# A change to a kernel

A Trainium2 kernel in raw Bass. Each change is traced through the code before it is run; then its result is given, and at the end why.

## The inputs

From the reference program:

~~~python
kernel_name = 'mk_seq_postln_d2_jaxref_r8_9ca7a5'
~~~

The reference program's inputs, by name, type and shape:

~~~text
L0_attn_x: float32 [8, 512, 128]
L0_attn_w_qkv: float32 [384, 128]
L0_attn_w_out: float32 [128, 128]
L0_attn_gamma: float32 [128]
L0_attn_beta: float32 [128]
L0_ffn_keys: float32 [16, 128]
L0_ffn_w1: float32 [16, 512, 128]
L0_ffn_b1: float32 [16, 512]
L0_ffn_w2: float32 [16, 128, 512]
L0_ffn_b2: float32 [16, 128]
L0_ffn_rw: float32 [16, 128]
L0_ffn_rb: float32 [16]
L1_attn_W_write: float32 [128, 128]
L1_attn_W_read: float32 [128, 128]
L1_attn_decay: float32 []
L1_attn_log_alpha: float32 []
L1_ffn_Wr: float32 [128, 8]
L1_ffn_Wg: float32 [8, 128, 512]
L1_ffn_Wu: float32 [8, 128, 512]
L1_ffn_Wd: float32 [8, 512, 128]
~~~

## The kernel

This version passes the check below. Parts that the changes do not touch are left out, as marked.

~~~python
from contextlib import ExitStack
import concourse.bass as bass
from concourse import mybir
F32 = mybir.dt.float32
BF16 = mybir.dt.bfloat16
U32 = mybir.dt.uint32
I32 = mybir.dt.int32
ALU = mybir.AluOpType
ACT = mybir.ActivationFunctionType
AX = mybir.AxisListType.X
P = 128
D = 128
B, L = 8, 512
T = L // P
NT = B * T
H, HD = 16, 8
HALF = 16
G = 4
# ... lines 19 to 22 left out
VG = 4 * HD
# ... lines 24 to 26 left out
QB, KB = 32, 64
# ... lines 28 to 35 left out
REGION = B * L + TILE
# ... lines 37 to 41 left out
XW = 2 * D + 2
RING = 4
W1_AT, W2_AT = 0, E0 * HID
WG_AT = 0
WU_AT = E1 * HID
WD_AT = 2 * E1 * HID
# ... lines 48 to 54 stand in the diff
C_EVEN = C_CAUSAL + L
C_COLS = C_EVEN + 1
CB_IDENT, CB_TRI, CB_ONES, CB_BAND, CB_SEL = 0, 128, 256, 384, 896
CB_COLS = CB_SEL + H * P
def max_tiles(experts, k):
    n = (B * L * k + experts * (TILE - 1)) // TILE
    return -(-n // RING) * RING
TILES = max_tiles(E0, K0)
FIN = 4
LOOK = 2
class Chain:
    def __init__(self, eng, sem, base=0):
        self.eng, self.sem, self.base, self.n = eng, sem, base, 0
    def link(self, ins):
        ins.then_inc(self.sem, 1)
        self.n += 1
        self.eng.wait_ge(self.sem, self.base + self.n)
        return ins
# ... lines 73 to 78 left out
def bc(ap, axis, n):
    ap = ap.unsqueeze(axis)
    shape = list(ap.shape)
    shape[axis] = n
    return ap.to_broadcast(shape)
def program(nc, x_in, w_all, wq_s, wk_s, wv_t, wo_t, gamma, beta, keys_t, rw_t, rb, b1, b2,
            w_write, w_read_t, decay, log_alpha, wr, const, const_b, out):
    ctx = ExitStack()
    with ctx:
        scope = ctx
        def sb(name, shape, dt=F32):
            return scope.enter_context(nc.sbuf_tensor(name, shape, dt))
        def pb(name):
            return ctx.enter_context(nc.psum_tensor(name, [P, 512], F32))
        def sem(name):
            return ctx.enter_context(nc.semaphore(name))
# ... lines 95 to 101 stand in the diff
        ident_b = cb[:, CB_IDENT:CB_IDENT + P]
        tri = cb[:, CB_TRI:CB_TRI + P]
# ... lines 104 to 106 left out
        row_no = cf[:, C_ROW:C_ROW + 1]
        steps = cf[:, C_STEP:C_STEP + E0]
        nmat = cf[:, C_NMAT:C_NMAT + L]
        even = cf[:, C_EVEN:C_EVEN + 1]
        causal = cf[:, C_CAUSAL:C_CAUSAL + L]
# ... lines 112 to 173 left out
        wqs = sb("wqs", [P, 512])
        wks = sb("wks", [P, 512])
# ... lines 176 to 178 left out
        mv = sb("mv", [P, T, 2])
        ve = sb("ve", [P, T])
# ... lines 181 to 187 stand in the diff
        one_of = sb("one_of", [P, G * 5 * HD])
        nm = sb("nm", [P, 2, H])
# ... lines 190 to 193 left out
        prob = sb("prob", [P, G, 4 * P])
        rden = sb("rden", [P, P])
        ao_t = sb("ao_t", [P, 2, L])
# ... lines 197 to 221 left out
        pm = [sb(f"pm{e}", [P, L - e * P]) for e in range(T)]
# ... lines 223 to 234 left out
        proj = [pb("proj0"), pb("proj1")]
        xbank = pb("xbank")
        num_ps, den_ps = avbank[:, 0:P], avbank[:, 384:512]
        lg_ps = proj[1][:, 0:T * E0].rearrange("p (t e) -> p t e", t=T)
        last_rk_ps = proj[1][:, P:P + T * E0].rearrange("p (t e) -> p t e", t=T)
# ... lines 240 to 243 left out
        h_bank, y_bank = s_bank + t_bank, [avbank, proj[0]]
        v_bank, ws_bank, r_bank = avbank, t_bank + s_bank, proj[0]
        x1_ts = [x1_t, x1_tl[:, :]]
        tiles = [max_tiles(E0, K0), max_tiles(E1, K1)]
        experts = [E0, E1]
        top = [K0, K1]
# ... lines 250 to 256 stand in the diff
         y2_ready, var3_ready, rstd3_ready, x2_ready, x2_turned, x2_copied, vv_ready, vv_copied,
         ws_ready, decayed, reads_ready, y3_ready, comb_done, out_ready, yf_ready, dlog_ready, x1_spread,
# ... lines 259 to 265 stand in the diff
                "y2_ready var3_ready rstd3_ready x2_ready x2_turned x2_copied vv_ready vv_copied "
                "ws_ready decayed reads_ready y3_ready comb_done out_ready yf_ready dlog_ready x1_spread "
# ... lines 268 to 286 left out
        x_tiles = x_in.rearrange("b (t p) d -> p (b t) d", p=P)
        def value_at(par, w):
# ... lines 289 to 294 stand in the diff
        def experts_of(eng, n, first, count):
            which = {nc.tensor: mybir.EngineType.PE, nc.scalar: mybir.EngineType.Activation}[eng]
# ... lines 297 to 313 left out
        def over_attention(eng, body, ch=None, steps=0):
# ... lines 315 to 327 left out
        LOADS, LOADS_ACT, LOADS_LATER = 13, 4, 5
# ... lines 329 to 333 left out
        def _(sp):
            for dst, src in [(xres[:, 0:T, :], x_tiles[:, 0:T, :]), (cf[:, 0:C_NMAT], const[:, 0:C_NMAT]),
# ... lines 336 to 342 left out
                sp.dma_start(dst, src).then_inc(loaded, 16)
            for dst, src in [(xres[:, T:NT, :], x_tiles[:, T:NT, :]), (wo[:, :], wo_t), (b1_sb[:, :], b1),
                             (wr_sb[:, :], wr), (cf[:, C_NMAT:C_COLS], const[:, C_NMAT:C_COLS])]:
                sp.dma_start(dst, src).then_inc(loaded_later, 16)
            half = H // 2
            band_of = const_b[:, CB_BAND:CB_BAND + P]
            far, near = band_of[2 * QB:3 * QB, 0:HALF], band_of[QB:2 * QB, HALF:HALF + KB]
            for j in range(P // QB):
                rows = slice(QB * j, QB * j + QB)
                whole = [k for k in range(3) if (j, k) not in ((0, 0), (P // QB - 1, 2))]
                sp.dma_start(mask_s[rows, whole[0]:whole[-1] + 1, :], bc(near, 1, len(whole))).then_inc(masks_in, 16)
            last = slice(P - QB, P)
            for dst, src in [(mask_s[0:QB, 0, 0:HALF], far), (mask_s[0:QB, 0, HALF:KB], near[:, HALF:KB]),
                             (mask_s[last, 2, KB - HALF:KB], far), (mask_s[last, 2, 0:KB - HALF], near[:, 0:KB - HALF])]:
                sp.dma_start(dst, src).then_inc(masks_in, 16)
# ... lines 358 to 364 left out
            sp.dma_start(mov[H:P, :, :], bc(const_b[0:P - H, CB_IDENT:CB_IDENT + MQ], 1, 2)).then_inc(masks_in, 16)
# ... lines 366 to 380 left out
            def expert_tiles(n):
# ... lines 382 to 403 left out
                def group(g):
                    first = type(g) is int and g == 0
                    second = type(g) is int and g == 1
                    rows = rows_of(0, RING) if first else rows_of(RING * g - RING, 2 * RING)
# ... lines 408 to 416 left out
                rows = rows_of(RING * more, RING)
                for u in range(RING):
                    numbers_of(rows[u], u, None if u < 2 else RING * more + u - 1, more)
            def load_outputs(n, b):
                dst, at = (gat0, gat1)[n], b % (2, FIN)[n]
# ... lines 422 to 450 left out
        def _(pool):
            def rows_from(n):
                k_n = top[n]
                for par in range(2):
                    ins = pool.iota(x1p[:, par, :, 0:k_n, 2 * D:XW].bitcast(I32), [[P * k_n, T], [1, k_n]],
                                    base=(par - 2) * L * k_n, channel_multiplier=k_n)
                return ins
            for edge in (slice(0, HALF), slice(HALF + L, 2 * HALF + L)):
                pool.memset(kst[:, :, :, edge], 0.0)
            pool.memset(one_of[:, :].rearrange("p (g x) -> p g x", g=G)[:, :, HD:5 * HD], 0.0)
            for n in range(2):
# ... lines 462 to 472 stand in the diff
                pool.tensor_tensor(rstd[:, :], ve[:, :], nhalf, ALU.pow).then_inc(rstd_ready, 1)
            def body(b, i, par, prev, nxt, nxt2):
                for w in range(NW):
                    for g in range(G):
# ... lines 477 to 488 left out
                    if w < CPB_0:
                        pool.wait_ge(hi_done, CPB_0 * b + w + 1)
                        at = (b * CPB_0 + w) * CH
                        pool.tensor_tensor(w0_lo[:, bass.ds(at, CH)], w_raw[:, w % 2, :],
                                           w0_hi[:, bass.ds(at, CH)], ALU.subtract).then_inc(lo_done, 1)
            def paced_scatter(par, w, g, win):
                pool.wait_ge(exp_done, G * win + g + 1)
# ... lines 496 to 506 left out
            def low_rows(n, b, par):
                pool.wait_ge(x1_high, B * n + b + 1)
                pool.tensor_tensor(x1p[:, par, :, 0, D:2 * D], x1f[:, :, :],
                                   x1p[:, par, :, 0, 0:D], ALU.subtract).then_inc(x1_low, 1)
# ... lines 511 to 519 left out
            def low_weights(b, i, par, k):
                c = CPB_1 * b + k
                pool.wait_ge(hi_done, CHUNKS_0 + c + 1)
                pool.tensor_tensor(w1_lo[:, bass.ds(c * CH, CH)], w_raw[:, (par * CPB_1 + k) % 2, :],
                                   w1_hi[:, bass.ds(c * CH, CH)], ALU.subtract).then_inc(lo_done, 1)
# ... lines 525 to 541 left out
            def final_scales(b):
# ... lines 543 to 548 left out
                pool.tensor_tensor(shift[:, :], minus_mean[:, :], rstd2[:, :], ALU.mult).then_inc(scaled, 1)
# ... lines 550 to 590 left out
        def _(dve):
# ... lines 592 to 595 left out
            dve.tensor_tensor(keys2[:, :], keys_sb[:, 0, :], keys_sb[:, 0, :], ALU.mult).then_inc(keys_ready, 1)
            dve.scalar_tensor_tensor(out=g_route[:, :], in0=keys_sb[:, 0, :], scalar=2.0, in1=keys_sb[:, 1, :],
                                     op0=ALU.mult, op1=ALU.add)
            dve.wait_ge(routes_ready, 1)
            ch.link(dve.tensor_tensor(c_route[:, :], rb_sb[:, :], rt_lg[:, 0, :], ALU.subtract))
            dve.tensor_reduce(fours[:, :], ident[:, RING:P].rearrange("p (a b) -> p a b", b=RING)[:, :, 0], AX.X, ALU.add)
            dve.tensor_copy(b2t[0:E0, :], b2_raw[0:E0, :])
            ch.link(dve.tensor_copy(b2_hi[32:32 + E0, :], b2_raw[32:32 + E0, :]))
            ch.link(dve.tensor_tensor(b2t[32:32 + E0, :], b2_raw[32:32 + E0, :], b2_hi[32:32 + E0, :], ALU.subtract))
            def stats(src, st, m, v, ready):
                for t in range(T):
                    ins = dve.bn_stats(st[:, t, :], src(t))
                ch.link(ins)
# ... lines 609 to 611 left out
                ch.link(ins)
                dve.tensor_scalar(v[:, :], m[:, :, 1], EPS, None, ALU.add).then_inc(ready, 1)
            def prep_stats(b):
                stats(lambda t: xres[:, b * T + t, :], stat, mv, ve, var_ready)
            def prep_xhat(b):
                dve.wait_ge(rstd_ready, b + 1)
                dve.wait_ge(xhat_turned, b)
                for t in range(T):
# ... lines 620 to 631 stand in the diff
                                  AX.X, ALU.max, negate=True).then_inc(max_done, 1)
            def split_max(b, phase):
                dve.wait_ge(max_done, 2 * G * b + G * phase + G)
# ... lines 635 to 637 left out
                ch.link(dve.tensor_copy(nmx[:, phase, :, :, 0:H // 2], nm_of))
                dve.tensor_tensor(nmx[:, phase, :, :, H // 2:H], nm_of, nmx[:, phase, :, :, 0:H // 2],
                                  ALU.subtract).then_inc(nm_split, 1)
            def divide(win, w, par, beside=None):
# ... lines 642 to 645 left out
                ch.link(dve.reciprocal(rden[:, 0:NQ[w]], den_ps[:, 0:NQ[w]]))
                dve.tensor_tensor(ao_t[:, par, lo:hi], num_ps[:, 0:NQ[w]], rden[:, 0:NQ[w]], ALU.mult).then_inc(ao_ready, 1)
            def take_logits(n, b):
                dve.wait_ge(lg_ready[n], b + 1)
                if n == 0:
                    dve.tensor_tensor(lg[:, :, :], lg_ps, bc(c_route[:, :], 1, T), ALU.add).then_inc(logits_taken, 1)
                    dve.wait_ge(logits_taken, b + 1)
                else:
                    ch.link(dve.tensor_copy(lg[:, :, 0:E1], rt_lg[:, :, 0:E1]))
            def choose(n):
# ... lines 656 to 665 left out
                dve.tensor_tensor(dtop[:, :, 0:k_n], mx8[:, :, 0:k_n], mx8[:, :, 0:1].to_broadcast([P, T, k_n]),
                                  ALU.subtract).then_inc(d_ready[n], 1)
                ch.link(dve.tensor_copy(idf[:, :, 0:k_n], ix8[:, :, 0:k_n]))
            def mark(n):
# ... lines 670 to 673 left out
                with nc.allow_low_precision(reason="the sums are 0 or 1"):
                    dve.tensor_reduce(mk, oh.rearrange("p t k e -> p t e k"), AX.X, ALU.add).then_inc(mask_ready[n], 1)
            def take_ranks(n, b, ranks):
                e_n = experts[n]
                dve.wait_ge(rank_ready[n], b + 1)
                dve.tensor_tensor(r2[:, :, 0:e_n], ranks[:, :, 0:e_n], bc(base_e[:, 0:e_n], 1, T),
                                  ALU.add).then_inc(rank_used[n], 1)
# ... lines 681 to 700 left out
            def next_rows(n, par):
                rows = x1p[:, par, :, 0:top[n], 2 * D:XW].bitcast(I32)
                dve.tensor_scalar(rows, rows, 2 * L * top[n], None, ALU.add)
            def tile_table(n):
# ... lines 705 to 707 left out
                dve.tensor_tensor(tails[0:1, 0:e_n], cnt[0:1, 0:e_n], base_e[0:1, 0:e_n], ALU.add).then_inc(tails_ready[n], 1)
# ... lines 709 to 723 left out
                dve.scalar_tensor_tensor(out=tile_e[:, 5:6], in0=tile_e[:, 2:3], scalar=tile_e[:, 3:4],
                                         in1=cnt[:, 0:1], op0=ALU.mult, op1=ALU.add).then_inc(table_ready[n], 1)
# ... lines 726 to 729 left out
            def expert_tiles(n):
                def group(g):
                    ch = Chain(dve, tile_step[n], 2 * RING * g)
                    for u in range(RING):
# ... lines 734 to 740 left out
                        if n == 0:
                            for half in range(2):
                                c = slice(2 * half, 2 * half + 2)
                                dve.wait_ge(act_done[n], 2 * j + half + 1)
                                ch.link(dve.tensor_copy(h_hi[:, par, c, :], act_out[:, par, c, :]))
                                dve.tensor_tensor(h_lo[:, par, c, :], act_out[:, par, c, :], h_hi[:, par, c, :],
                                                  ALU.subtract).then_inc(split_done[n], 1)
                        else:
                            for c in range(NC_H):
                                dve.wait_ge(act_done[n], NC_H * j + c + 1)
                                dve.tensor_tensor(hid[:, par, c, :], act_out[:, par, c, :], h_bank[c][:, TILE:2 * TILE],
                                                  ALU.mult).then_inc(gated, 1)
                            for half in range(2):
                                c = slice(2 * half, 2 * half + 2)
                                dve.wait_ge(gated_high, 2 * j + half + 1)
                                dve.tensor_tensor(h_lo[:, par, c, :], hid[:, par, c, :], h_hi[:, par, c, :],
                                                  ALU.subtract).then_inc(split_done[n], 1)
# ... lines 758 to 787 left out
            def decay_of(b, e):
                dve.wait_ge(ws_ready, T * b + e + 1)
                dve.tensor_tensor(pm[e][:, :], ws_bank[e][:, 0:L - e * P],
                                  decay_m[:, 0:L - e * P], ALU.mult).then_inc(decayed, 1)
            def linear_body(b, i, par, prev, nxt, nxt2):
                dve.wait_ge(reads_ready, b + 1)
                dve.scalar_tensor_tensor(out=y3[:, :, :].rearrange("p t d -> p (t d)"),
                                         in0=x2w[:, :, :].rearrange("p t d -> p (t d)"), scalar=2.0,
                                         in1=r_bank[:, :], op0=ALU.mult, op1=ALU.add).then_inc(y3_ready, 1)
# ... lines 797 to 829 left out
            def final_sums(b):
# ... lines 831 to 834 left out
                for k in range(K1):
                    for t in range(T):
                        before = xres[:, b * T + t, :] if k == 0 else yf[:, par, t, :]
                        ins = dve.scalar_tensor_tensor(out=yf[:, par, t, :], in0=gat1[:, b % FIN, t, k, :],
                                                       scalar=wres[:, b * T + t, k:k + 1], in1=before,
                                                       op0=ALU.mult, op1=ALU.add)
                    if k < K1 - 1:
                        ch.link(ins)
# ... lines 843 to 847 left out
            def residual(b):
                dve.wait_ge(o_ready, b + 1)
                dve.scalar_tensor_tensor(out=y[:, :, :].rearrange("p t d -> p (t d)"),
                                         in0=xres[:, bass.ds(b * T, T), :].rearrange("p t d -> p (t d)"), scalar=2.0,
                                         in1=proj[0][:, :], op0=ALU.mult, op1=ALU.add).then_inc(y_ready, 1)
# ... lines 853 to 855 left out
            def normalise(b, i, par, kept=True):
                if kept:
                    dve.wait_ge(x1_kept, b)
                dve.wait_ge(scattered[par], 16 * T * K0 * i)
# ... lines 860 to 869 stand in the diff
                        beside = None
# ... lines 871 to 873 left out
                    if w < 2:
# ... lines 875 to 881 stand in the diff
                    if w == 1:
# ... lines 883 to 902 stand in the diff
                            take_logits(0, b - 1)
# ... lines 904 to 906 left out
                    if w == 4 and nxt:
                        for g in range(G):
# ... lines 909 to 913 left out
                    if w == 4 and not nxt:
                        weigh(0, b - 1)
                        take_ranks(0, b - 1, last_rk_ps)
# ... lines 917 to 929 stand in the diff
            max_of(0, 0, 3)
# ... lines 931 to 953 left out
            dve.tensor_tensor(decay_m[:, :], decay_m[:, :], causal, ALU.mult).then_inc(decay_ready, 1)
# ... lines 955 to 970 left out
        def _(act):
            for dst, src in [(wqs[:, :], wq_s), (wks[:, :], wk_s), (cb[:, :], const_b), (wv[:, :], wv_t)]:
                act.dma_start(dst, src).then_inc(loaded_act, 16)
            act.wait_ge(loaded, 16 * LOADS)
            def prep(b):
# ... lines 976 to 984 stand in the diff
                    ins = nc.scalar.copy(value_at(par, w),
                                         proj[1][:, w * P:w * P + P].rearrange("p (t g d) -> p t g d", t=4, g=G))
                ins.then_inc(v_copied, 1)
                act.wait_ge(v_ready, 2 * b + 2)
                nc.scalar.copy(value_at(par, 4),
                               proj[0][:, 0:P].rearrange("p (t g d) -> p t g d", t=4, g=G)).then_inc(v_copied, 1)
            def lay_max(win, w):
                act.wait_ge(nm_ready, win + 1)
                nc.scalar.copy(mov[0:H, :, 0:NQ[w]], nm_ps[:, :, 0:NQ[w]]).then_inc(nm_laid, 1)
            def probs(win, w, g):
                act.wait_ge(st_ready, G * win + g + 1)
# ... lines 996 to 998 left out
            def high_rows(n, b, i, par):
                act.wait_ge(x1_ready, B * n + b + 1)
                act.wait_ge((scattered, scattered1)[n][par], 16 * T * top[n] * i)
                nc.scalar.copy(x1p[:, par, :, 0, 0:D], x1f[:, :, :]).then_inc(x1_high, 1)
            def spread(n, b, par):
                act.wait_ge(x1_low, B * n + b + 1)
                for t in range(T):
                    ins = nc.scalar.copy(x1p[:, par, t, 1:top[n], 0:2 * D].bitcast(F32),
                                         bc(x1p[:, par, t, 0, 0:2 * D].bitcast(F32), 1, top[n] - 1))
                ins.then_inc(x1_spread, 1)
            def keep(b):
                nc.scalar.copy(xres[:, bass.ds(b * T, T), :], x1f[:, :, :]).then_inc(x1_kept, 1)
            def copy_x1(b, bank):
# ... lines 1012 to 1021 stand in the diff
                    probs(win, w, 1)
# ... lines 1023 to 1029 stand in the diff
                    if w == 4 and not nxt:
                        route(0, b - 1)
                        spread(0, b - 1, 1 - par)
                    probs(win, w, 2)
                    probs(win, w, 3)
                    if w == 4 and nxt:
# ... lines 1036 to 1062 stand in the diff
                                       w_raw[:, w % 2, :]).then_inc(hi_done, 1)
                    if w == 4 and not nxt:
# ... lines 1065 to 1068 left out
            def expert_tiles(n):
                def take_out(j, u, use):
# ... lines 1071 to 1073 left out
                    nc.scalar.copy(ysb[:, u, :, :], y_bank[u % 2][:, 0:S2 * D].rearrange("p (s d) -> p s d", s=S2)
                                   ).then_inc(y_done[n], 1)
                def group(g):
                    es = experts_of(act, n, RING * g, RING) if n == 0 else None
                    for u in range(RING):
# ... lines 1079 to 1090 left out
                        else:
# ... lines 1092 to 1099 left out
                            for half in range(2):
                                c = slice(2 * half, 2 * half + 2)
                                act.wait_ge(gated, NC_H * j + 2 * half + 2)
                                nc.scalar.copy(h_hi[:, par, c, :], hid[:, par, c, :]).then_inc(gated_high, 1)
# ... lines 1104 to 1108 left out
            def keep_x2_turned(b):
                act.wait_ge(x2_turned, b + 1)
                nc.scalar.copy(x2_t[:, 1:L + 1], proj[1][:, :]).then_inc(x2_copied, 1)
            def keep_values(b):
                act.wait_ge(vv_ready, b + 1)
                nc.scalar.copy(vv[:, :, :].rearrange("p t d -> p (t d)"), v_bank[:, :]).then_inc(vv_copied, 1)
            def linear_body(b, i, par, nxt, nxt2):
                def high_weights(k):
                    at = par * CPB_1 + k
                    act.wait_ge(raw_in[at % 2], 16 * (CHUNKS_0 // 2 + CPB_1 * i + at // 2 + 1))
                    nc.scalar.copy(w1_hi[:, bass.ds((CPB_1 * b + k) * CH, CH)],
# ... lines 1120 to 1123 left out
                nc.scalar.copy(x1_tl[:, :], xbank[:, :]).then_inc(x1_copied, 1)
# ... lines 1125 to 1137 left out
            nc.scalar.activation(dlog[:, :], dexp[:, :], ACT.Ln, bias=1.0).then_inc(dlog_ready, 1)
            act.wait_ge(wc_ready, 1)
# ... lines 1140 to 1147 stand in the diff
            over_attention(act, body)
            high_rows(0, B - 1, B // 2 - 1, 1)
            copy_x1(B - 1, proj[0])
# ... lines 1151 to 1154 left out
            act.wait_ge(loaded_later, 16 * LOADS_LATER)
# ... lines 1156 to 1171 left out
        def _(pe):
# ... lines 1173 to 1177 left out
            def turn(b):
                pe.wait_ge(xhat_ready, b + 1)
# ... lines 1180 to 1197 stand in the diff
                for g in gs:
                    at = 2 * G * b + G * phase + g
                    if not (type(at) is int and at < 2):
                        pe.wait_ge(max_done, at - 1)
                    pe.matmul(s_bank[g % 2][:, :].rearrange("p (s t k) -> p s t k", s=2, t=4), ident_b,
                              bc(mask_s[:, phase:phase + 2, :], 2, 4), start=True, stop=True)
                for s in range(2):
                    for t in range(4):
                        for j in range(P // QB):
                            q = (2 * phase + s) * P + QB * j
                            for g in gs:
                                rows, at = slice(32 * g, 32 * g + 32), 4 * KB * s + KB * t
                                ins = pe.matmul(s_bank[g % 2][QB * j:QB * j + QB, at:at + KB], qst[rows, par, t, q:q + QB],
                                                kst[rows, par, t, q:q + KB], start=False, stop=True,
                                                skip_group_check=True, tile_position=(32 * g, QB * j))
                                if (s, t, j) == (1, 3, P // QB - 1):
                                    ins.then_inc(s_ready, 1)
            def turn_max(b, w):
# ... lines 1216 to 1219 left out
                for s in range(lo // P, (hi - 1) // P + 1):
                    q0, q1 = max(lo, P * s), min(hi, P * s + P)
                    for half in range(2):
                        ins = pe.matmul(nm_ps[:, half, q0 - lo:q1 - lo], nmx[:, s // 2, s % 2, half, :],
                                        ident_b[:, q0 - P * s:q1 - P * s], start=first, stop=True, skip_group_check=True)
                        first = False
                ins.then_inc(nm_ready, 1)
            def scores_t(win, w, par, gs):
                nq, lo = NQ[w], QLO[w]
                banks = [t_bank[g % 2][:, 0:4 * nq].rearrange("p (t q) -> p t q", t=4) for g in gs]
                for g in gs:
                    if g >= 2 or not (type(win) is int and win == 0):
                        pe.wait_ge(exp_done, G * win + g - 1)
                for t in range(4):
                    for g, bank in zip(gs, banks):
                        rows = slice(32 * g, 32 * g + 32)
# ... lines 1236 to 1239 left out
                for g, bank in zip(gs, banks):
                    for t in range(4):
                        c = 4 * g + t
                        ins = pe.matmul(bank[:, t, :], lay[:, (lo - WIN[w]) // HALF, c % (H // 2), :],
                                        mov[:, c // (H // 2), 0:nq], start=False, stop=True, skip_group_check=True)
                    ins.then_inc(st_ready, 1)
            def weighted(win, w, par, g):
                if g == 0 and not (w == 0 and type(win) is int and win == 0):
                    pe.wait_ge(ao_ready, win)
                pe.wait_ge(exp_done, G * win + g + 1)
                nq = NQ[w]
                ones = one_of[:, 4 * HD * g:4 * HD * g + 4 * HD]
                for dst in (num_ps, den_ps):
                    for t in range(4):
                        ins = pe.matmul(dst[32 * t:32 * t + 32, 0:nq],
                                        value_block(par, w, t, g) if dst is num_ps else ones,
                                        prob[:, g, t * nq:(t + 1) * nq],
                                        start=g == 0 and dst is num_ps, stop=True,
                                        skip_group_check=True, tile_position=(0, 32 * t))
                if g == G - 1:
                    ins.then_inc(av_ready, 1)
            def project_out(b, par):
                pe.wait_ge(ao_ready, NW * (b + 1))
                for t in range(T):
                    ins = pe.matmul(proj[0][:, t * P:(t + 1) * P], ao_t[:, par, t * P:(t + 1) * P], wo[:, :],
                                    start=True, stop=True)
# ... lines 1266 to 1274 stand in the diff
                    scores_t(win, w, par, (0, 1))
# ... lines 1276 to 1282 stand in the diff
                        weighted(win - 1, (w - 1) % NW, par if w > 0 else 1 - par, 3)
                    if w == 0:
                        if prev == 2:
                            ranks(0, b - 2, rk_ps)
                        if nxt:
                            pe.wait_ge(v_copied, 2 * (b + 1))
# ... lines 1289 to 1305 stand in the diff
                        if prev:
                            pe.wait_ge(logits_taken, b)
# ... lines 1308 to 1321 stand in the diff
                        ranks(0, b - 1, last_rk_ps)
                    if w < NW - 1:
# ... lines 1324 to 1337 stand in the diff
                    ins = pe.transpose(bank[:, t * P:(t + 1) * P], x1f[:, t, :], ident)
                ins.then_inc(x1_turned, 1)
            def logits(n, b, dst):
                pe.wait_ge(x1_copied, B * n + b + 1)
                for t in range(T):
                    ins = pe.matmul(dst[:, t, 0:experts[n]], x1_ts[n][:, t * P:(t + 1) * P], (g_route, wr_sb)[n][:, :],
                                    start=True, stop=True)
                ins.then_inc(lg_ready[n], 1)
            def ranks(n, b, dst):
# ... lines 1347 to 1350 left out
                dst, mk = dst[:, :, 0:e_n], mask[:, :, 0:e_n]
                pe.matmul(dst, tri, mk, start=True, stop=True)
                for t in range(T - 1):
                    pe.matmul(dst[:, t + 1:T, :], ones_b, bc(mk[:, t, :], 1, T - 1 - t), start=False,
                              stop=True, skip_group_check=True)
                pe.matmul(dst, ones_b, bc(carry_b[n][:, :], 1, T), start=False, stop=True,
                          skip_group_check=True).then_inc(rank_ready[n], 1)
            def tile_table(n):
# ... lines 1359 to 1362 left out
                for c in range(2):
                    pe.transpose(xbank[0:1, c * P:(c + 1) * P], tile_e[:, 4 + c:5 + c], ident)
# ... lines 1365 to 1367 left out
            def expert_tiles(n):
# ... lines 1369 to 1374 left out
                def outputs(j, u, e, last):
# ... lines 1376 to 1382 left out
                    for half in range(2):
                        pe.wait_ge(split_done[n], 2 * j + half + 1)
                        for k in range(S2):
                            dst, rows = y_bank[par][:, k * D:(k + 1) * D], slice(k * P, (k + 1) * P)
# ... lines 1387 to 1456 left out
                ranks(1, b, rank_ps)
# ... lines 1458 to 1465 stand in the diff
                scores(0, 0, 0, gs)
            pe.wait_ge(loaded_later, 16 * LOADS_LATER)
# ... lines 1468 to 1473 left out
            turn_x1(0, B - 1, proj[0])
# ... lines 1475 to 1486 left out
def constants():
    import numpy as np
    row = np.arange(P)
    cf = np.zeros((P, C_COLS), np.float32)
    cf[:, C_IDENT:C_IDENT + P] = np.eye(P)
    part = row % 32 // HD
# ... lines 1493 to 1513 left out
def kernel(**inputs):
# ... lines 1515 to 1527 left out
    cf, cb = constants()
# ... lines 1529 to 1557 left out
~~~

## The check

Each version is built for the chip and then run in the instruction-level simulator with its race detector on. The run must end, and the outputs must be finite and agree with the reference within bounds. A version can fail by a data race, a semaphore race, a deadlock, NaN or inf, wrong values, a read of memory that it has not written, or a refusal by the build. The simulator fills memory that was never written with NaN and refuses most reads of bytes that still belong to an earlier tile. The race detector takes semaphore waits and drains, with what follows from them, as order. Queue order serves between TensorE's matmuls and transposes, except in the row-tile case below; on another engine it does not order a compute instruction's write after an earlier compute instruction's read, whatever the distance. It also counts as data races, when nothing orders them, two engines on one PSUM bank and 32-partition quadrant, reads included; two matmuls from different row tiles of one tiling mode into one bank and quadrant; and two Pool instructions in which different Q7 cores both read or both write the same 16 partitions, the cores being counted from each operand's start partition. A wait on an engine's compute instruction covers its earlier compute instructions. Most reads of SBUF or PSUM bytes last written under another tensor's name are refused, padding included.

## Change 1, to the kernel above

~~~diff
--- before.py
+++ after.py
@@ -48,7 +48,7 @@
 SCALE = float(HD) ** -0.5
 DEPTH_SCALE = 12.0 ** -0.5
 DVE_STEPS = 21
-STACK_BANK = [1, 1, 1, 0, 1, 0, 1, 0]
+STACK_BANK = [1, 0] * 4
 DVE_STEPS_1 = 20
 C_IDENT, C_NEG, C_IOTA, C_BASE, C_NHALF, C_ROW, C_STEP = 0, 128, 130, 146, 162, 166, 167
 C_NMAT, C_CAUSAL = 183, 183 + L
@@ -95,7 +95,6 @@
         cf = sb("cf", [P, C_COLS])
         cb = sb("cb", [P, CB_COLS], BF16)
         ident = cf[:, C_IDENT:C_IDENT + P]
-        neg_low = cf[:, C_NEG:C_NEG + 2]
         iota_e = cf[:, C_IOTA:C_IOTA + E0]
         base_e = cf[:, C_BASE:C_BASE + E0]
         nhalf = cf[:, C_NHALF:C_NHALF + T]
@@ -181,7 +180,10 @@
         rstd = sb("rstd", [P, T])
         xh = sb("xh", [P, T, D])
         xn_t = sb("xn_t", [P, L])
-        hi16 = sb("hi16", [P, 2, L], BF16)
+        w_once = sb("w_once", [P, 2, P])
+        qk_half = sb("qk_half", [P, 2, 2, L], BF16)
+        rows_of_head = sb("rows_of_head", [P, 4 * HD])
+        spread_of = sb("spread_of", [P, 2, 2, G, 4, HD], BF16)
         qst = sb("qst", [P, 2, G, L], BF16)
         kst = sb("kst", [P, 2, G, L + 2 * HALF], BF16)
         vf = sb("vf", [P, 2, NW, 4, G * VG])
@@ -250,7 +252,7 @@
         xs = [nc.dram_tensor(f"xs{n}", [experts[n] * REGION, XW], BF16).ap() for n in range(2)]
         yt = [nc.dram_tensor(f"yt{n}", [B * L * top[n], D], F32).ap() for n in range(2)]
         (loaded, loaded_act, loaded_later, hi_done, lo_done, pool_step, dve_step, routes_ready, init_done, var_ready, rstd_ready, gated, gated_high,
-         xhat_ready, xhat_turned, xn_ready, proj_ready, half_ready, stack_ready, v_ready, v_copied,
+         xhat_ready, xhat_turned, xn_ready, proj_ready, half_ready, halves_split, built, stack_even, stack_odd, spread_ready, w_once_ready, v_ready, v_copied,
          s_ready, max_done, nm_ready, nm_split, st_ready, exp_done, av_ready, ao_ready, nm_laid, v_zero,
          o_ready, y_ready, var2_ready, rstd2_ready, x1_ready, x1_turned, x1_copied, x1_kept, x1_high, x1_low,
          stored, keys_ready, wc_ready, gamma_ready, decay_ready, expd_ready,
@@ -259,7 +261,7 @@
          to_init, masks_in, logits_taken) = [
             sem(n) for n in (
                 "loaded loaded_act loaded_later hi_done lo_done pool_step dve_step routes_ready init_done var_ready rstd_ready gated gated_high "
-                "xhat_ready xhat_turned xn_ready proj_ready half_ready stack_ready v_ready v_copied "
+                "xhat_ready xhat_turned xn_ready proj_ready half_ready halves_split built stack_even stack_odd spread_ready w_once_ready v_ready v_copied "
                 "s_ready max_done nm_ready nm_split st_ready exp_done av_ready ao_ready nm_laid v_zero "
                 "o_ready y_ready var2_ready rstd2_ready x1_ready x1_turned x1_copied x1_kept x1_high x1_low "
                 "stored keys_ready wc_ready gamma_ready decay_ready expd_ready "
@@ -289,6 +291,8 @@
             return vf[:, par, w, :, :].rearrange("p t (g x) -> p t g x", g=G)[:, :, :, 0:HD]
         def value_block(par, w, t, g):
             return vf[:, par, w, t, 3 * HD * g:3 * HD * g + 4 * HD]
+        def stack_of(par, j):
+            return qst[:, par, j, :] if j < G else kst[:, par, j - G, HALF:HALF + L]
         def more_groups(eng, n):
             return eng.value_load(table[0:1, TILES:TILES + 1], min_val=B * L * top[n] // (RING * TILE) - 1,
                                   max_val=tiles[n] // RING - 1)
@@ -462,11 +466,17 @@
                 pool.memset(carry[n][:, :], 0.0)
                 pool.memset(carry_b[n][:, :], 0.0)
             pool.memset(b2t[:, :], 0.0)
+            pool.memset(spread_of[:, :, :, :, :, :], 0.0)
             pool.memset(tail_rows[:, :, 0:2 * D], 0.0)
             pool.iota(tail_rows[:, :, 2 * D:XW].bitcast(I32), [[1, S2]], base=B * L * K0, channel_multiplier=S2)
             rows_from(0)
             pool.memset(ones_f[:, :], 1.0)
             pool.memset(one_of[:, :].rearrange("p (g x) -> p g x", g=G)[:, :, 0:HD], 1.0).then_inc(init_done, 1)
+            pool.wait_ge(loaded_act, 16 * LOADS_ACT)
+            for s in range(2):
+                ins = pool.tensor_copy(w_once[:, s, :].rearrange("p (h d) -> p h d", d=HD),
+                                       (wqs, wks)[s][:, :].rearrange("p (h x) -> p h x", x=4 * HD)[:, :, 0:HD])
+            ins.then_inc(w_once_ready, 1)
             pool.wait_ge(loaded, 16 * LOADS)
             def rstd_of(b):
                 pool.wait_ge(var_ready, b + 1)
@@ -620,12 +630,13 @@
                     ins = dve.tensor_scalar(xh[:, t, :], xres[:, b * T + t, :], mv[:, t, 0:1], rstd[:, t:t + 1],
                                             ALU.subtract, ALU.mult)
                 ins.then_inc(xhat_ready, 1)
-            def prep_stack(b, par, j):
-                dve.wait_ge(half_ready, 2 * G * b + j + 1)
-                dst = qst[:, par, j, :] if j < G else kst[:, par, j - G, HALF:HALF + L]
-                dve.scalar_tensor_tensor(out=dst, in0=hi16[:, j % 2, :], scalar=neg_low[:, j // G:j // G + 1],
-                                         in1=proj[STACK_BANK[j]][:, :], op0=ALU.mult,
-                                         op1=ALU.add).then_inc(stack_ready, 1)
+            def split_half(b, s):
+                dve.wait_ge(half_ready, 2 * b + s + 1)
+                dve.tensor_tensor(qk_half[:, s, 1, :], proj[1 - s][:, :], qk_half[:, s, 0, :],
+                                  ALU.subtract).then_inc(halves_split, 1)
+            def take_odd(b, par, j):
+                dve.wait_ge(built, 2 * G * b + j + 1)
+                dve.tensor_copy(stack_of(par, j), proj[STACK_BANK[j]][:, :]).then_inc(stack_odd, 1)
             def max_of(b, phase, g):
                 dve.wait_ge(s_ready, 2 * G * b + G * phase + g + 1)
                 dve.tensor_reduce(nm[:, :, 4 * g:4 * g + 4], s_bank[g % 2][:, :].rearrange("p (s t k) -> p s t k", s=2, t=4),
@@ -860,10 +871,9 @@
                 next_rows(0, par)
                 norm_apply(b + 1, lambda t: x1f[:, t, :], x1_ready)
             def body(b, i, par, prev, nxt, nxt2):
-                def stack(*js):
-                    for j in js:
-                        if nxt:
-                            prep_stack(b + 1, 1 - par, j)
+                def odd(j):
+                    if nxt:
+                        take_odd(b + 1, 1 - par, j)
                 for w in range(NW):
                     win = b * NW + w
                     if w > 0 or prev:
@@ -875,7 +885,9 @@
                         max_of(b, 1, 2 * w)
                         max_of(b, 1, 2 * w + 1)
                     if w == 0:
-                        stack(0, 1)
+                        if nxt:
+                            split_half(b + 1, 0)
+                            split_half(b + 1, 1)
                         if prev == 2:
                             weigh(0, b - 2)
                             place(0, b - 2, par)
@@ -883,20 +895,18 @@
                         if prev:
                             residual(b - 1)
                         split_max(b, 1)
-                        stack(2)
                         if prev:
                             residual_stats(b - 1)
-                        stack(3)
+                        odd(1)
                     if w == 2:
-                        stack(4)
+                        odd(3)
                         if nxt2:
                             prep_stats(b + 2)
-                        stack(5)
+                        odd(5)
                         if prev:
                             normalise(b - 1, i - 1 + par, 1 - par, prev == 2)
-                        stack(6)
+                        odd(7)
                     if w == 3:
-                        stack(7)
                         if nxt2:
                             prep_xhat(b + 2)
                         if prev:
@@ -917,13 +927,20 @@
                         place(0, b - 1, 1 - par)
             prep_stats(0)
             prep_xhat(0)
-            for j in range(2 * G):
-                prep_stack(0, 0, j)
-                if j == 1:
-                    dve.wait_ge(loaded_later, 16 * LOADS_LATER)
-                    prep_stats(1)
-                if j == 5:
-                    prep_xhat(1)
+            ch.link(dve.tensor_reduce(rows_of_head[:, :], ident.rearrange("p (t x) -> p x t", t=4), AX.X, ALU.add))
+            head_rows = rows_of_head[:, :].rearrange("p (g d) -> p g d", g=G)
+            for s, half, parts in ((0, 0, slice(0, 2)), (0, 1, slice(2, 4)), (1, 0, slice(0, 3, 2)), (1, 1, slice(1, 4, 2))):
+                ins = dve.tensor_copy(spread_of[:, s, half, :, parts, :], bc(head_rows, 2, 2))
+            ins.then_inc(spread_ready, 1)
+            split_half(0, 0)
+            split_half(0, 1)
+            take_odd(0, 0, 1)
+            dve.wait_ge(loaded_later, 16 * LOADS_LATER)
+            prep_stats(1)
+            take_odd(0, 0, 3)
+            take_odd(0, 0, 5)
+            prep_xhat(1)
+            take_odd(0, 0, 7)
             max_of(0, 0, 0)
             max_of(0, 0, 1)
             max_of(0, 0, 2)
@@ -976,9 +993,12 @@
                 act.wait_ge(xhat_turned, b + 1)
                 nc.scalar.activation(xn_t[:, :], proj[0][:, :], ACT.Identity, bias=gb[:, 1:2],
                                      scale=gb[:, 0:1]).then_inc(xn_ready, 1)
-            def half(b, j):
-                act.wait_ge(proj_ready, 2 * G * b + j + 1)
-                nc.scalar.copy(hi16[:, j % 2, :], proj[STACK_BANK[j]][:, :]).then_inc(half_ready, 1)
+            def half(b, s):
+                act.wait_ge(proj_ready, 2 * b + s + 1)
+                nc.scalar.copy(qk_half[:, s, 0, :], proj[1 - s][:, :]).then_inc(half_ready, 1)
+            def take_even(b, par, j):
+                act.wait_ge(built, 2 * G * b + j + 1)
+                nc.scalar.copy(stack_of(par, j), proj[STACK_BANK[j]][:, :]).then_inc(stack_even, 1)
             def values(b, par):
                 act.wait_ge(v_ready, 2 * b + 1)
                 for w in range(4):
@@ -1012,10 +1032,9 @@
                 act.wait_ge(x1_turned, b + 1)
                 nc.scalar.copy(x1_t, bank[:, :]).then_inc(x1_copied, 1)
             def body(b, i, par, prev, nxt, nxt2):
-                def halves(*js):
-                    for j in js:
-                        if nxt:
-                            half(b + 1, j)
+                def even(j):
+                    if nxt:
+                        take_even(b + 1, 1 - par, j)
                 for w in range(NW):
                     win = b * NW + w
                     probs(win, w, 0)
@@ -1023,7 +1042,7 @@
                     if w == 0 and nxt:
                         prep(b + 1)
                     if w == 2:
-                        halves(4)
+                        even(2)
                     if w == 3 and prev:
                         copy_x1(b - 1, proj[1])
                         high_rows(0, b - 1, i - 1 + par, 1 - par)
@@ -1036,27 +1055,23 @@
                         values(b + 1, 1 - par)
                     if w == 0 and prev == 2:
                         route(0, b - 2)
-                    if w == 0:
-                        halves(0)
+                    if w == 0 and nxt:
+                        half(b + 1, 0)
                     if w == 1:
-                        halves(2)
+                        even(0)
                     if w == 2:
-                        halves(5)
-                    if w == 3:
-                        halves(7)
+                        even(4)
                     if w < NW - 1:
                         lay_max(win + 1, w + 1)
                     elif nxt:
                         lay_max(win + 1, 0)
+                    if w == 0 and nxt:
+                        half(b + 1, 1)
                     if w == 0 and prev == 2:
                         spread(0, b - 2, par)
                         keep(b - 2)
-                    if w == 0:
-                        halves(1)
-                    if w == 1:
-                        halves(3)
                     if w == 2:
-                        halves(6)
+                        even(6)
                     if w < CPB_0:
                         act.wait_ge(raw_in[w % 2], 16 * (CPB_0 // 2 * b + w // 2 + 1))
                         nc.scalar.copy(w0_hi[:, bass.ds((b * CPB_0 + w) * CH, CH)],
@@ -1140,8 +1155,10 @@
             nc.scalar.activation(wc[:, :], avbank[:, 0:D], ACT.Identity, scale=alpha[:, 0:1])
             act.wait_ge(init_done, 1)
             prep(0)
-            for j in range(2 * G):
-                half(0, j)
+            for s in range(2):
+                half(0, s)
+            for j in range(0, 2 * G, 2):
+                take_even(0, 0, j)
             values(0, 0)
             act.wait_ge(masks_in, 16 * MASKS)
             lay_max(0, 0)
@@ -1180,18 +1197,29 @@
                 for t in range(T):
                     ins = pe.transpose(proj[0][:, t * P:(t + 1) * P], xh[:, t, :], ident)
                 ins.then_inc(xhat_turned, 1)
-            def stacks(b, j):
-                if j >= 1:
-                    pe.wait_ge(stack_ready, 2 * G * b + j - (j > 2))
-                src = (wqs if j < G else wks)[:, (j % G) * P:(j % G + 1) * P]
-                pe.matmul(proj[STACK_BANK[j]][:, :], src, xn_t[:, :], start=True, stop=True).then_inc(proj_ready, 1)
+            def project(b, s):
+                pe.matmul(proj[1 - s][:, :], w_once[:, s, :], xn_t[:, :], start=True, stop=True).then_inc(proj_ready, 1)
+            def stacks(b, *js):
+                for j in js:
+                    pe.wait_ge(halves_split, 2 * b + j // G + 1)
+                    if j >= 2:
+                        pe.wait_ge((stack_even, stack_odd)[j % 2], G * b + j // 2)
+                for half in range(2):
+                    for j in js:
+                        rows = slice(32 * (j % G), 32 * (j % G) + 32)
+                        ins = pe.matmul(proj[STACK_BANK[j]][:, :],
+                                        spread_of[rows, j // G, half, :, :, :].rearrange("p g x d -> p (g x d)"),
+                                        qk_half[rows, j // G, half, :], start=half == 0, stop=half == 1,
+                                        skip_group_check=True)
+                        if half == 1:
+                            ins.then_inc(built, 1)
             def values(b):
-                pe.wait_ge(stack_ready, 2 * G * b + 7)
+                pe.wait_ge(stack_even, G * b + G)
                 for w in range(4):
                     ins = pe.matmul(proj[1][:, w * P:(w + 1) * P], xn_t[:, WIN[w]:WIN[w] + P], wv[:, :],
                                     start=True, stop=True)
                 ins.then_inc(v_ready, 1)
-                pe.wait_ge(stack_ready, 2 * G * b + 8)
+                pe.wait_ge(stack_odd, G * b + G)
                 pe.matmul(proj[0][:, 0:P], xn_t[:, WIN[4]:WIN[4] + P], wv[:, :], start=True,
                           stop=True).then_inc(v_ready, 1)
             def scores(b, par, phase, gs):
@@ -1266,9 +1294,8 @@
                 ins.then_inc(o_ready, 1)
             def body(b, i, par, prev, nxt, nxt2):
                 def stack(*js):
-                    for j in js:
-                        if nxt:
-                            stacks(b + 1, j)
+                    if nxt:
+                        stacks(b + 1, *js)
                 for w in range(NW):
                     win = b * NW + w
                     before = w > 0 or prev
@@ -1276,7 +1303,8 @@
                     if w < 2:
                         scores(b, par, 1, (2 * w, 2 * w + 1))
                     if w == 4 and nxt:
-                        pe.wait_ge(stack_ready, 2 * G * (b + 2))
+                        pe.wait_ge(stack_even, G * (b + 2))
+                        pe.wait_ge(stack_odd, G * (b + 2))
                         scores(b + 1, 1 - par, 0, (0, 1))
                     if before:
                         weighted(win - 1, (w - 1) % NW, par if w > 0 else 1 - par, 2)
@@ -1289,17 +1317,15 @@
                             turn(b + 1)
                     if w == 1 and prev:
                         if nxt:
-                            pe.wait_ge(xn_ready, b + 2)
+                            pe.wait_ge(halves_split, 2 * (b + 2))
                         project_out(b - 1, 1 - par)
                     if w == 2:
-                        stack(4)
+                        stack(2, 3)
                     if w == 3 and prev:
                         if nxt:
-                            pe.wait_ge(stack_ready, 2 * G * (b + 1) + 7)
+                            pe.wait_ge(stack_even, G * (b + 2))
                         turn_x1(0, b - 1, proj[1])
                     scores_t(win, w, par, (2, 3))
-                    if w == 3:
-                        stack(7)
                     if w == 3 and prev:
                         logits(0, b - 1, lg_ps)
                     if w == 4 and nxt:
@@ -1308,14 +1334,13 @@
                         values(b + 1)
                     if w == 4 and nxt:
                         scores(b + 1, 1 - par, 0, (2, 3))
-                    if w == 0:
-                        if nxt:
-                            pe.wait_ge(xn_ready, b + 2)
+                    if w == 0 and nxt:
+                        pe.wait_ge(xn_ready, b + 2)
+                        project(b + 1, 0)
+                    if w == 1:
                         stack(0)
-                    if w == 1:
-                        stack(2)
                     if w == 2:
-                        stack(5)
+                        stack(4, 5)
                     weighted(win, w, par, 0)
                     weighted(win, w, par, 1)
                     if w == 4 and not nxt:
@@ -1324,14 +1349,14 @@
                         turn_max(b, w + 1)
                     elif nxt:
                         turn_max(b + 1, 0)
-                    if w == 0:
-                        stack(1)
+                    if w == 0 and nxt:
+                        project(b + 1, 1)
                     if w == 1:
                         if nxt and prev:
                             pe.wait_ge(y_ready, b)
-                        stack(3)
+                        stack(1)
                     if w == 2:
-                        stack(6)
+                        stack(6, 7)
             def turn_x1(n, b, bank):
                 pe.wait_ge(x1_ready, B * n + b + 1)
                 for t in range(T):
@@ -1458,8 +1483,12 @@
             turn(0)
             pe.wait_ge(xn_ready, 1)
             pe.wait_ge(loaded_act, 16 * LOADS_ACT)
-            for j in range(2 * G):
-                stacks(0, j)
+            pe.wait_ge(w_once_ready, 1)
+            for s in range(2):
+                project(0, s)
+            pe.wait_ge(spread_ready, 1)
+            for j in range(0, 2 * G, 2):
+                stacks(0, j, j + 1)
             values(0)
             pe.wait_ge(masks_in, 16 * MASKS)
             for gs in ((0, 1), (2, 3)):
~~~

### Trace

1. Hunks in order.
- `STACK_BANK` becomes `[1, 0] * 4`: even stacks use `proj[1]`, odd stacks use `proj[0]`. `neg_low` is dropped.
- `hi16` is replaced by `w_once`, `qk_half`, `rows_of_head` and `spread_of`, all in SBUF.
- Semaphores: `stack_ready` goes; `halves_split`, `built`, `stack_even`, `stack_odd`, `spread_ready` and `w_once_ready` come.
- `stack_of(par, j)` names the `qst`/`kst` slice.
- Pool: a memset of `spread_of`, and two copies into `w_once`.
- DVE: `split_half` and `take_odd` replace `prep_stack`; the body calls and prologue move, and `spread_of` is filled.
- ACT: `half(b, s)` and `take_even(b, par, j)`; body and prologue calls move.
- PE: `project(b, s)` into `proj[1 - s]`, `stacks(b, *js)` with K=32 matmuls, new waits in `values`, and body and prologue changes.

2. Names: both semaphore lists swap `stack_ready` for the same six names in the same order, so each variable gets its own semaphore. No printed line still uses `stack_ready`, `hi16` or `neg_low`.

3. Space: `w_once` adds 1024 B, `qk_half` 4096 B against 2048 B of `hi16`, `rows_of_head` 128 B and `spread_of` 2·2·4·4·8·2 = 1024 B per partition. Net growth is 4224 B. The other allocations are partly left out, so no total can be formed.

4. Who writes `w_once`? Pool waits `loaded_act` at 16·4, then copies `[P,16,8]` from `wqs` and from `wks`. The increment sits on the second copy, and a wait on it covers the first. PE waits `w_once_ready, 1` before `project(0, 0)`. Both copies are SBUF to SBUF, legal for Pool. Their cores keep their own 16 partitions. Closed.

5. Who writes `spread_of`? Pool memsets it before `init_done`. DVE fills it after `prep_xhat(0)`, which waits `rstd_ready, 1`, an increment of a later Pool instruction; that covers the memset. `rows_of_head` goes through `ch.link`, so the copies that read it wait. The shapes agree: destination `[P,G,2,HD]`, source `bc(head_rows, 2, 2)` = `[P,4,2,8]`. `slice(0,3,2)` gives parts 0 and 2, `slice(1,4,2)` gives 1 and 3. PE waits `spread_ready, 1` before the first stack. Closed.

6. Values: projection row 8h+d holds head h. Stack j takes rows 32j..32j+31, heads 4j..4j+3, and `spread_of` sends row 8g+d of that group to columns 32g+8x+d. For q, the high half goes to x=0,1 and the low half to x=2,3; for k, high goes to 0,2 and low to 1,3. All four high/low products come out. The matmul operands are bf16 with K=32, M=128, N=512, one bank. Closed on arithmetic.

7. Row tiles: do stacks from different row groups meet in one bank? Stack 0 uses rows 0-31 into `proj[1]`, stack 1 rows 32-63 into `proj[0]`. Stack 2 returns to `proj[1]` only after `pe.wait_ge(stack_even, G*b + 1)`; that increment follows `act.wait_ge(built, 8b+1)`, and `built` reaches 8b+1 on stack 0's second matmul. Stack 3 waits `stack_odd` at 4b+1 likewise. Neighbouring row tiles in one bank are thus ordered. Both halves of one stack share one row tile. Closed.

8. Now the projection banks. `project(b, 0)` writes `proj[1]`; `project(b, 1)` writes `proj[0]`. The readers are ACT, `nc.scalar.copy(qk_half[:, s, 0, :], proj[1 - s][:, :])`, and DVE, `dve.tensor_tensor(qk_half[:, s, 1, :], proj[1 - s][:, :], ...)`. So `proj[1]` is free once `halves_split` is 2b+1, and `proj[0]` once it is 2b+2, since DVE splits s=0 first. Which count does stack 1 wait for?

9. Stack 1 writes `proj[STACK_BANK[1]]` = `proj[0]`. Its wait is `pe.wait_ge(halves_split, 2 * b + j // G + 1)`; with b=0, j=1 this is 0+0+1 = 1. The extra wait `if j >= 2` does not apply. The formula follows the data that stack 1 reads (q, s=0), not the bank that it overwrites (k, s=1).

10. Prologue by hand, b=0.
- PE: `project(0,0)` makes `proj_ready` 1, `project(0,1)` makes it 2. It waits `spread_ready` ≥ 1, then `stacks(0, 0, 1)` waits `halves_split` ≥ 1 twice. Half 0 then runs stack 0 into `proj[1]` and stack 1 into `proj[0]` with start=True.
- ACT: `half(0,0)` makes `half_ready` 1; `half(0,1)` reads `proj[0]` and makes it 2.
- DVE: the `spread_ready` increment comes before any split. `split_half(0,0)` makes `halves_split` 1. `split_half(0,1)` waits `half_ready` ≥ 2, reads `proj[0]`, and makes `halves_split` 2.

At `halves_split` = 1, DVE's read of `proj[0]` is still to come, and ACT's read in `half(0,1)` may be unfinished too.

11. Does another wait order them? Between `project(0, 1)` and stack 1, PE waits only for `spread_ready` and `halves_split` ≥ 1. Both are satisfied by DVE instructions issued before `split_half(0, 1)`. `halves_split` = 1 implies `half_ready` ≥ 1 only, so it does not cover `half(0, 1)`. Nothing orders PE's write of `proj[0]` after either read. They share all four quadrants of the bank, so this is also a bank conflict: the Trainium skill's PSUM page says that a TensorE write and a VectorE or ScalarE access to one bank and quadrant at once raise a collision and can return wrong data.

12. Is the body ordered? In a middle trip with `prev` and `nxt`, `pe.wait_ge(halves_split, 2 * (b + 2))` stands before `project_out`, which comes ahead of `stack(1)` in w=1. That equals 2(b+1)+2, so it closes. At b=0 with no `prev`, that line is skipped, and `stack(1)` for batch 1 waits only for 2·1+0+1 = 3 where 4 is needed. The same missing edge returns unless another wait in that trip happens to cover it. Stacks 4 to 7 wait for 2b+2 and close.

13. Other bank uses: `values(b)` writes `proj[1]` after `stack_even` = 4b+4 and `proj[0]` after `stack_odd` = 4b+4. `turn_x1` in w=3 waits `stack_even` at 4(b+2), all four even stacks of batch b+1. Both close.

14. Could a cycle stop it sooner? In the prologue ACT runs both halves before the takes, PE issues both projections before any stack, and DVE splits before `take_odd(0,0,1)`. `take_odd(0,0,1)` waits `built` ≥ 2, which stacks 0 and 1 reach without another DVE step. No cycle appears there. Each new semaphore has one incrementing engine, so no mixed counts arise.

15. Weighing: operands look legal and spreads agree. The missing wait for the second split before stack 1 overwrites `proj[0]` is met in the prologue and holds on every schedule, because no chain of waits joins the accesses. Wrong k low halves could follow, but the race detector would report the unordered accesses first. The b=0 body trip ranks after it. The forecast is a data race on `proj[0]` between PE's stack 1 and the reads in `split_half(0, 1)` and `half(0, 1)`.

Verdict before the run: it fails with a data race (chance of passing: 3 in 100).

### Result

The version failed with a data race.

~~~text
PsumBankConflict: PSUM bank conflict (core 0): Activation READ(proj0) and the earlier PE WRITE(proj0) both use PSUM bank 5, partitions 0-31, and nothing orders them: the earlier instruction is PE instruction #12 and engine Activation is only synchronized with PE instructions through #8.
Prior Instruction I-7547 :  PE Matmult out=[dt.float32@proj0_set:[[512, 128], [1, 512]]] in=[dt.bfloat16@qk_half_set+66048:[[2048, 32], [1, 512]], dt.bfloat16@spread_of_set+16512:[[512, 32], [1, 128]]] start_tensor_calc=False stop_tensor_calc=True tile_size=(32, 128) tile_position=(32, 0)  update:S[built]++1
Current Instruction I-5667 : ACT TensorCopy wait:S[proj_ready]>=2 out=[dt.bfloat16@qk_half_set+1024:[[2048, 128], [1, 512]]] in=[dt.float32@proj0_set:[[512, 128], [1, 512]]]  update:S[half_ready]++1
~~~

## Trying a fix

Steps 8 to 11 already found this fault: `stacks(0, 0, 1)` passes at `halves_split` 1, so stack 1, PE #12, overwrites `proj0`, bank 5, while ACT, synchronized with PE through #8, still has to read it. Every odd stack must wait for the second split; `stacks` also serves step 12's body trip.

~~~diff
--- before.py
+++ after.py
@@ -1202,5 +1202,5 @@
             def stacks(b, *js):
                 for j in js:
-                    pe.wait_ge(halves_split, 2 * b + j // G + 1)
+                    pe.wait_ge(halves_split, 2 * b + max(j // G, j % 2) + 1)
                     if j >= 2:
                         pe.wait_ge((stack_even, stack_odd)[j % 2], G * b + j // 2)
~~~

Stack 1 now waits for 2b+2, which `split_half(b, 1)` raises after both it and `half(b, 1)` have read `proj[0]`; stack 0 still needs only 2b+1. Neither split depends on a stack of its batch, and PE issues both projections earlier, so no cycle appears. No space or count changes. The remaining risk is a fault in the body or in left-out lines that the prologue fault hid; the printed bank handovers otherwise close, so a pass is likely. Chance of passing: 87 in 100.

The patched version passed the check.

The run confirms that the new count orders stack 1 after both reads of `proj[0]`; the patched version was not run on a chip. The patch cures the fault. In `stacks(0, 0, 1)` both waits precede stack 0, which loses its overlap with the second split. Only stack 1 lacked the order: stack 3 was already covered by `stack_odd`, raised after that split, and stacks 5 and 7 already waited for 2b+2.

## Why change 1 failed

The deciding rule, in the check's text and on the PSUM page of the Trainium skill, is that accesses by two engines to one bank and quadrant must be ordered. Before the change, `stack_ready` gave that order: `prep_stack` raised it after ACT and DVE had both read the bank. The fault can show on a chip too: overlapping accesses raise `PSUM_COLLISION` and reads return wrong data, and a late read takes stack values instead of k.

The trace in hindsight. The forecast was right. Steps 8 to 11 decided it and hold. The message names the ACT read; the DVE read in `split_half(0, 1)` lacked the same order but is not named. Step 6 gives the rows and heads of stack j rightly only for j below 4; the k stacks use `j % G`. Step 3 formed no total because allocations are left out. Step 12 left the b=0 body trip open "unless another wait" covers it. The failing run stopped in the prologue and says nothing of that trip; the patched version removes the question, since its wait for batch 1 is 2·1+1+1 = 4. Its pass also bears out in the simulator the closings on row tiles, values and deadlock.

To carry over. When a matmul reads one staged result but overwrites a PSUM bank holding another, check its semaphore count against the last reader of the overwritten bank as well as the producer of its operands, starting with the first trip of the prologue.
